# A change to a kernel

A Trainium2 kernel in raw Bass. Each change is traced through the code before it is run; then its result is given, and at the end why.

## The inputs

The reference program's inputs, by name, type and shape:

~~~text
x: float32 [1536, 512]
src: int32 [26112]
dst: int32 [26112]
edge_type_2: int32 [26112]
edge_weight: float32 [26112]
L0_gnn_img_feats: float32 [64, 36, 1024]
L0_gnn_Wf: float32 [512, 256]
L0_gnn_bf: float32 [256]
L0_gnn_Wi: float32 [1024, 256]
L0_gnn_bi: float32 [256]
L0_gnn_Wa: float32 [256, 1]
L0_gnn_ba: float32 [1]
L0_gnn_Wn: float32 [512, 512]
L0_gnn_bn: float32 [512]
L0_gnn_Wim: float32 [1024, 512]
L0_gnn_bim: float32 [512]
L0_gnn_Wap: float32 [1024, 512]
L0_gnn_bap: float32 [512]
L1_gnn_basis1: float32 [30, 512, 512]
L1_gnn_att1: float32 [2, 30]
L1_gnn_gate_w1: float32 [2, 512, 1]
L1_gnn_root1: float32 [512, 512]
L1_gnn_bias1: float32 [512]
L1_gnn_basis2: float32 [30, 512, 512]
L1_gnn_att2: float32 [2, 30]
L1_gnn_gate_w2: float32 [2, 512, 1]
L1_gnn_root2: float32 [512, 512]
L1_gnn_bias2: float32 [512]
L2_gnn_W1: float32 [512, 512]
L2_gnn_b1: float32 [512]
L2_gnn_Ws: float32 [4, 512, 512]
L2_gnn_bs: float32 [4, 512]
L2_gnn_eps: float32 [5]
L3_gnn_weight: float32 [512, 512]
L3_gnn_bias: float32 [512]
~~~

## The kernel

This version passes the check below. Parts that the changes do not touch are left out, as marked.

~~~python
import concourse.bass as bass
from concourse import mybir
from contextlib import ExitStack
F32, F16, BF16 = mybir.dt.float32, mybir.dt.float16, mybir.dt.bfloat16
I32 = mybir.dt.int32
ALU, ACT, AX = mybir.AluOpType, mybir.ActivationFunctionType, mybir.AxisListType
P = 128
N, D = 1536, 512
NT = N // P
E = 26112
ET = E // P
EC = ET + 4
ER = ET // 2
W = 16
NW = N // W
# ... lines 16 to 30 left out
RG, PJ = 36, 256
FAR = 1000.0
def tick(r, i):
    return NT * r + i + 1
def program(nc, ins, out):
    with ExitStack() as ctx:
        def sb(name, shape, dt):
            return ctx.enter_context(nc.sbuf_tensor(name, shape, dt))
        def sem(name):
            return ctx.enter_context(nc.semaphore(name))
        adj = sb("adj", [P, 3, NT, N], F16)
        hs = sb("hs", [P, 2, 2, NT, D], F16)
        xt = sb("xt", [P, NT, 4, P], F32)
        ident = sb("ident", [P, P], F32)
        ident16 = sb("ident16", [P, P], F16)
        psum = ctx.enter_context(nc.psum_tensor("psum", [P, 8, 512], F32))
        hflat = hs[:, :, :, :, :].rearrange("p a b c d -> p (a b c d)")
        wb = sb("wb", [P, 2, 4, D], F32)
        ua = sb("ua", [P, 2, D], F32)
        vt = sb("vt", [P, D], F32)
        ones = sb("ones", [P, P], BF16)
        img_t = sb("img_t", [P, 8, RG], F32)
        one_pad = sb("one_pad", [P, 64], F32)
        wa = sb("wa", [P, 2], F32)
        bcols = sb("bcols", [P, 2, 4], F32)
        pbias = sb("pbias", [P, 2, RG], F32)
        bcol = sb("bcol", [P, 8], F32)
        norm2 = sb("norm2", [P, NT], F32)
# ... lines 59 to 64 stand in the diff
        gates = sb("gates", [P, 2, NT, 2], F32)
        gw = sb("gw", [P, 2, 4, 32], F32)
        attv = sb("attv", [P, 2, 2], F32)
        attc = sb("attc", [P, 2, 2], F32)
        attm = sb("attm", [P, 4], F32)
        attw = sb("attw", [P, 2, 33], F32)
        def part(buf, byte, shape, dt=F32):
            n = 1
            for d in shape:
                n *= d
            v = buf[:, byte // 2:(byte + n * 4) // 2].bitcast(dt)
            if len(shape) == 1:
                return v
            names = "abcd"[:len(shape)]
            return v.rearrange(f"p ({' '.join(names)}) -> p {' '.join(names)}", **{k: n_ for k, n_ in zip(names, shape)})
        H1 = 2 * NT * D * 2
        wt = part(hflat, 0, [4, D])
        wbm = part(hflat, 8192, [4, D])
        wi = part(hflat, 16384, [8, PJ])
        wn_t = part(hflat, 16384, [4, D])
        x_first = part(hflat, H1, [NT, D])
# ... lines 86 to 88 left out
        g2 = part(hflat, H1 + 18432, [D])
        g_t = part(hflat, H1 + 20480, [4, RG])
        att = part(hflat, H1 + 22528, [NT, RG])
        first_st = part(hflat, H1 + 24256, [5, NT])
        moments = first_st[:, 0:2, :].rearrange("p a t -> p (a t)").rearrange("p (t a) -> p t a", a=2)
        img = ua[:, :, :].rearrange("p a n -> p (a n)")
        wf = wb[:, 0, :, 0:PJ]
        X_GROUPS = ((0, 4), (4, 7), (7, NT))
        X_ORDER = (9, 10, 11, 0, 1, 2, 3, 4, 5, 6, 7, 8)
        def x_group(i):
            return 0 if i < 4 else 1 if i < 7 else 2
# ... lines 100 to 106 left out
        squares8 = adj_flat[2][:, 0:8 * D].bitcast(BF16).rearrange("p (c n) -> p c n", c=8)
        squares4 = img.bitcast(BF16).rearrange("p (c n) -> p c n", c=4)
        wim = part(adj_flat[2], 18432, [8, D])
        wb_top = part(adj_flat[2], 18432 + 4096, [4, D])
        bap = part(adj_flat[2], 34816, [D])
# ... lines 112 to 115 left out
        for k, (buf, at0) in base.items():
            kits[k] = dict(xin=part(buf, at0, [2, D]), bb=part(buf, at0 + 4096, [2, D]),
                           mt=part(buf, at0 + 8192, [2, 4, P]), yb=part(buf, at0 + 12288, [2, D]))
        root = part(adj_flat[0], 0, [4, D])
        def squares_of(r):
            v = ua[:, :, :] if r - 1 in NORM_OF else kits[kit_of[r - 1]]["yb"]
            return v.bitcast(BF16)[:, :, 0:D]
        sup = part(hflat, 0, [NT, D])
        aw = part(adj[:, 1:3, :, :].rearrange("p m j n -> p (m j n)"), 0, [NT, N])
        xs_dram = [nc.dram_tensor(f"x{k}_scratch", [N, D], F32, kind="Internal").ap() for k in range(3)]
        as_dram = nc.dram_tensor("as_scratch", [P, NT * N], F16, kind="Internal").ap()
        ts_dram = nc.dram_tensor("ts_scratch", [P, NT * N], F16, kind="Internal").ap()
        wc_dram = [nc.dram_tensor(f"comb{k}_scratch", [8, P, D], F32, kind="Internal").ap() for k in range(2)]
# ... lines 129 to 145 left out
        basis = [flat[:, 0:4 * D * 2].bitcast(F32), lay(4 * D, F32)]
        for m in (1, 2):
            basis.append(adj[:, m, NT - 3:NT, :].rearrange("p j n -> p (j n)")[:, 0:4 * D * 2].bitcast(F32))
# ... lines 149 to 156 left out
        span = lay(2 * 2 * NW, F32, "p (f h w) -> p f h w", f=2, h=2)
        spant = lay(2 * NW, F32, "p (h w) -> p h w", h=2)
        trange = lay(4, F32)
        win16 = lay(NW, F32)
        tileno = lay(4, F32)
        wcol = lay(8, F32)
        wrow = lay(4 * NW, F32, "p (a w) -> p a w", a=4)
        wrow_i = lay(4 * NW, I32, "p (a w) -> p a w", a=4)
# ... lines 165 to 177 left out
        spare = wb[:, :, :, :].rearrange("p a b n -> p (a b n)")[:, 2 * NT * P:2 * NT * P + 2 * D].rearrange("p (k n) -> p k n", k=2)
# ... lines 179 to 199 left out
        weights = {k: sem("in_" + k) for k in ("wf", "wi", "img", "wim", "small", "wn", "wt", "wbm", "bap", "ts_a", "ts_b", "ts_in", "root", "l1a", "l1b", "aw", "att", "as_out", "as_in")}
        gin_in = [sem(f"gin_in{k}") for k in range(6)]
        bias_in = {}
        x_in = [sem(f"x_in{k}") for k in range(NT // 3)]
        tiny = sem("tiny_ready")
        U_BANK = (2, 3, 6)
        x_ps, x_cp, x_sq = sem("x_ps"), sem("x_cp"), sem("x_sq")
        proj_ps, proj_cp = sem("proj_ps"), sem("proj_cp")
        imgt_ps, imgt_cp, ip_ps, pb_ready = sem("imgt_ps"), sem("imgt_cp"), sem("ip_ps"), sem("pbias_ready")
# ... lines 209 to 218 left out
        u_ps, u_hi, u_lo = sem("u_ps"), sem("u_hi"), sem("u_lo")
        shifted = sem("u_shifted")
        acc_ps, acc_read = sem("acc_ps"), sem("acc_read")
# ... lines 222 to 225 left out
        var_ready, std_ready = sem("var_ready"), sem("std_ready")
# ... lines 227 to 248 left out
        def group_of(i):
            return [k for k, (a, b) in enumerate(STD_GROUPS) if a <= i < b][0]
# ... lines 251 to 254 left out
        side, by_window = [], {u: [] for u in range(NW)}
        for u in range(NW):
# ... lines 257 to 260 left out
            if u == NW - 1:
# ... lines 262 to 268 left out
        lot_of = {what: n for n, what in enumerate(side)}
# ... lines 270 to 289 left out
        PACKED = ((NW * MOST) << (FIRST_BITS + STEPS_BITS)) + (ET << STEPS_BITS) + MOST
        def unpack(v):
            why = "packed from values within these bounds"
            return (nc.s_assert_within((v >> STEPS_BITS) & ((1 << FIRST_BITS) - 1), 0, ET - 1, skip_runtime_bounds_check_because=why),
                    nc.s_assert_within(v & ((1 << STEPS_BITS) - 1), 1, MOST, skip_runtime_bounds_check_because=why),
                    nc.s_assert_within(v >> (FIRST_BITS + STEPS_BITS), 0, NW * MOST, skip_runtime_bounds_check_because=why))
        @block.sync
        def _(sp):
            for a, name in enumerate(("src", "dst", "edge_type_2")):
                sp.dma_start(erow_i[0:ER, a, :], ins[name].rearrange("(r e) -> r e", e=256)).then_inc(edges_in, 16)
            sp.dma_start(erow[0:ER, 3, :], ins["edge_weight"].rearrange("(r e) -> r e", e=256)).then_inc(edges_in, 16)
            def load_chunk(n):
                l, c = n // (CH // 2), n % (CH // 2)
                c = c // 2 + 16 * (c % 2)
                sp.dma_start(basis[basis_of(n)][0:120, :], bases[l][:, c * (4 * D):(c + 1) * (4 * D)]).then_inc(basis_in[basis_of(n)], 16)
# ... lines 305 to 324 left out
            def x_load(g):
                a, b = X_GROUPS[g]
                sp.dma_start(x_first[:, a:b, :], ins["x"][P * a:P * b, :].rearrange("(k p) d -> p k d", p=P)).then_inc(x_in[g], 16)
            for n in range(CH):
                l, c = n // (CH // 2), n % (CH // 2)
                lot = lot_of[("basis", l, c)]
                if n == FIRST_SMALL:
                    sp.wait_ge(c_ready, 8)
                if FIRST_SMALL <= n < FIRST_SMALL + N_SMALL:
                    to, of = small[n - FIRST_SMALL]
                    sp.dma_start(to, of, allow_slow_non_contiguous=True).then_inc(weights["small"], 16)
                if follower(n):
                    sp.wait_ge(side_ps, lot + 1)
# ... lines 338 to 340 left out
                if c % 2 == 0:
                    continue
                sp.wait_ge(side_out, side_copied(lot))
# ... lines 344 to 347 left out
            def x_tile(src, i):
                return src[P * i:P * i + P, :]
            x_load(0)
            x_load(1)
            sp.wait_ge(side_ps, len(side))
            sp.wait_ge(typed_summed, BLOCKS)
            sp.dma_start(wf, ins["L0_gnn_Wf"].rearrange("(k p) n -> p k n", p=P)).then_inc(weights["wf"], 16)
            for k in range(4):
                sp.wait_ge(comb_out[k], 64 * 9)
            sp.dma_start(img[0:RG, :], ins["L0_gnn_img_feats"][0]).then_inc(weights["img"], 16)
            sp.dma_start(wi, ins["L0_gnn_Wi"].rearrange("(k p) n -> p k n", p=P)).then_inc(weights["wi"], 16)
            sp.dma_start(wb[:, 1, :, :], ins["L0_gnn_Wn"].rearrange("(k p) n -> p k n", p=P)).then_inc(weights["wn"], 16)
            sp.wait_ge(side_out, side_copied(len(side) - 1))
            sp.dma_start(ts_dram[:, 0:TS_HALF], adj_flat[2][:, 0:TS_HALF]).then_inc(weights["ts_a"], 16)
            wap = ins["L0_gnn_Wap"].rearrange("(h k p) n -> h p k n", h=2, p=P)
            sp.dma_start(wt, wap[0]).then_inc(weights["wt"], 16)
            sp.dma_start(ts_dram[:, TS_HALF:], adj_flat[2][:, TS_HALF:]).then_inc(weights["ts_b"], 16)
            sp.wait_ge(weights["ts_b"], 16)
            sp.dma_start(wim, ins["L0_gnn_Wim"].rearrange("(k p) n -> p k n", p=P)).then_inc(weights["wim"], 16)
            sp.dma_start(wbm, wap[1]).then_inc(weights["wbm"], 16)
# ... lines 368 to 374 stand in the diff
                    if i < NT:
# ... lines 376 to 381 stand in the diff
            def relation(l, t):
                sp.dma_start(wb[:, t, :, :], wc_dram[l][4 * t:4 * t + 4].rearrange("j p o -> p j o")).then_inc(weights["l1" + "ab"[l]], 16)
            def roots(l):
                sp.dma_start(root, ins[f"L1_gnn_root{l + 1}"].rearrange("(k p) n -> p k n", p=P)).then_inc(weights["root"], 16)
            def first_load(i):
                if i >= 2:
                    sp.wait_ge(var_ready, i - 1)
                sp.dma_start(kits[0]["xin"][:, i % 2, :], x_tile(ins["x"], i)).then_inc(res_in[i % 2], 16)
            def first_store(i):
                sp.wait_ge(y_ready, tick(0, i))
                sp.dma_start(x_tile(xs_dram[0], i), kits[0]["yb"][:, i % 2, :]).then_inc(y_out[i % 2], 16)
            def gin_weights(l):
                r = 3 + l
                w_in = ins["L2_gnn_W1"] if l == 0 else ins["L2_gnn_Ws"][l - 1]
                sp.dma_start(wb[:, r % 2, :, :], w_in.rearrange("(k p) n -> p k n", p=P)).then_inc(gin_in[l], 16)
            def gin_bias(l):
                bias((3 + l) % 2, 2, ins["L2_gnn_b1"] if l == 0 else ins["L2_gnn_bs"][l - 1])
            sp.wait_ge(g_ps, 1)
# ... lines 400 to 405 left out
            sp.dma_start(as_dram, adj_flat[0]).then_inc(weights["as_out"], 16)
# ... lines 407 to 414 left out
            for i in range(5, 9):
                first_store(i)
            sp.wait_ge(acc_ps, tick(0, NT - 1))
            sp.wait_ge(weights["as_out"], 16)
            roots(0)
            for l in range(2):
                bias(l, 1, ins[f"L1_gnn_bias{l + 1}"])
            for i in range(9, NT):
                first_store(i)
            for k in range(2):
                sp.wait_ge(y_out[k], 16 * 6)
            sp.wait_ge(t_ps, tick(0, NT - 1))
            sp.dma_start(adj_flat[2], ts_dram).then_inc(weights["ts_in"], 16)
            sp.wait_ge(u_ps, tick(1, NT - 1))
            for t in range(2):
                relation(1, t)
            sp.wait_ge(o_ps, tick(1, NT - 1))
# ... lines 432 to 442 stand in the diff
            sp.dma_start(adj_flat[0], as_dram).then_inc(weights["as_in"], 16)
            sp.dma_start(aw, aw_dram).then_inc(weights["aw"], 16)
            for l in range(2, 5):
                sp.wait_ge(u_ps, tick(1 + l, NT - 1))
                gin_weights(l)
                sp.wait_ge(u_lo, tick(1 + l, NT - 1))
                gin_bias(l)
            sp.wait_ge(u_ps, tick(6, NT - 1))
            sp.dma_start(wb[:, 0, :, :], ins["L3_gnn_weight"].rearrange("(k p) n -> p k n", p=P)).then_inc(gin_in[5], 16)
            sp.wait_ge(u_lo, tick(6, NT - 1))
            bias(0, 2, ins["L3_gnn_bias"])
            norm_tiles(2, 2, xs_dram[1], xs_dram[2])
            norm_tiles(3, 2, xs_dram[2], out)
            for k in range(2):
                sp.wait_ge(y_out[k], 16 * 6 * 4)
        @block.gpsimd
        def _(pool):
            pool.memset(ident[:], 0.0).then_inc(c_ready, 1)
            pool.wait_ge(c_ready, 1)
            pool.affine_select(out=ident[:], in_=ident[:], compare_op=ALU.not_equal, fill=1.0, base=0,
                               pattern=[[-1, P]], channel_multiplier=1).then_inc(c_ready, 1)
            pool.wait_ge(c_ready, 2)
            pool.tensor_copy(pick[0:30, 0:120].rearrange("p (b j) -> p b j", j=4), ident[0:30, 0:30].unsqueeze(2).broadcast_to([30, 30, 4])).then_inc(picked, 1)
            pool.iota(win16, [[W, NW]], base=0, channel_multiplier=0,
# ... lines 467 to 474 left out
            pool.tensor_copy(ident16[:], ident[:])
# ... lines 476 to 493 left out
            for a, by in ((0, REL * TW), (1, REL * AWW)):
                x = pool.tensor_scalar(krel[:, 1, a, :], krel[:, 0, a, :], float(-by), None, ALU.add)
# ... lines 496 to 503 left out
        def _(dve):
            n_dve = [0]
            def step(ins_):
                n_dve[0] += 1
                ins_.then_inc(dve_done, 1)
                dve.wait_ge(dve_done, n_dve[0])
# ... lines 510 to 516 left out
            step(dve.tensor_tensor(erow[0:ER, 1, :], erow[0:ER, 1, :], erow[0:ER, 2, :], ALU.add))
            dve.scalar_tensor_tensor(erow[0:ER, 1, :], erow_d[0:ER, :], float(2 * NT), erow[0:ER, 1, :], ALU.mult, ALU.add)
            dve.scalar_tensor_tensor(erow[0:ER, 2, :], erow_d[0:ER, :], float(NT), erow[0:ER, 2, :], ALU.mult, ALU.add).then_inc(erow_ready, 1)
# ... lines 520 to 522 left out
            step(dve.tensor_scalar(trange[0:ER, 0:2], trange[0:ER, 0:2], float(-W), None, ALU.add))
# ... lines 524 to 544 left out
            for f in range(2):
                v = psum[0:NW, 2 + f, 0:2 * ER]
                x = dve.tensor_reduce(wcol[0:NW, f:f + 1], v, AX.X, ALU.max)
            step(x)
            step(dve.tensor_scalar(wcol[0:NW, 2:3], wcol[0:NW, 0:1], -1.0, FAR, ALU.mult, ALU.add))
            step(dve.tensor_scalar(wcol[0:NW, 2:3], wcol[0:NW, 2:3], float(ET - 1), None, ALU.min))
            step(dve.tensor_tensor(wcol[0:NW, 3:4], wcol[0:NW, 1:2], wcol[0:NW, 2:3], ALU.subtract))
            dve.tensor_scalar(wcol[0:NW, 3:4], wcol[0:NW, 3:4], float(1 - STEP), 1.0, ALU.add, ALU.max).then_inc(wcol_ready, 1)
# ... lines 553 to 555 left out
            step(dve.tensor_reduce(attm[0:120, :], ident[0:120, 0:120].rearrange("p (b j) -> p j b", j=4), AX.X, ALU.add))
# ... lines 557 to 561 left out
            v = psum[0:1, 4, 0:2 * NW].rearrange("p (a w) -> p a w", a=2)
            step(dve.tensor_copy(wrow_i[0:1, 0:2, :], v))
            step(dve.tensor_copy(wrow[0:1, 0:2, :], wrow_i[0:1, 0:2, :]))
            step(dve.tensor_tensor_scan(wrow[0:1, 2, :], wrow[0:1, 1, :], wrow[0:1, 1, :], 0.0, ALU.add, ALU.bypass))
# ... lines 566 to 574 left out
            def sum_types(s):
                for k in range(RING):
                    dve.wait_ge(*evicted(PER * s + PER - 1 - k))
                dve.tensor_tensor(adj[:, 0, :, P * s:P * s + P], typed[:, s % 2, 0, :, :], typed[:, s % 2, 1, :, :], ALU.add).then_inc(typed_summed, 1)
# ... lines 579 to 586 left out
            for w in range(NW):
# ... lines 588 to 593 left out
                if w + 1 < NW:
# ... lines 595 to 600 left out
                if w + 1 < NW:
# ... lines 602 to 605 left out
            for n, i in enumerate(X_ORDER):
                if i == 6:
                    dve.wait_ge(row_out, 16 * (NT + 1))
                dve.wait_ge(x_ps, n + 1)
                dve.tensor_copy(xt[:, i, :, :].rearrange("p k n -> p (k n)"), psum[:, 4 + n % 4, :]).then_inc(x_cp, 1)
# ... lines 611 to 618 left out
            dve.wait_ge(imgt_ps, 1)
            dve.tensor_copy(img_t[:, :, :].rearrange("p k r -> p (k r)"), psum[:, 2, 0:8 * RG]).then_inc(imgt_cp, 1)
# ... lines 621 to 623 left out
            dve.tensor_copy(g2[0:RG, 0:PJ], psum[0:RG, 3, 0:PJ]).then_inc(ip_cp, 1)
            wn_turned((0, 1))
            dve.wait_ge(weights["small"], 16 * N_SMALL)
            dve.wait_ge(ipt_ps, 1)
            for h in range(2):
                x = dve.tensor_scalar(pbias[:, h, :], psum[:, 3, PJ + RG * h:PJ + RG * h + RG], bcol[:, 2 + h:3 + h], bcol[:, h:h + 1], ALU.add, ALU.add)
# ... lines 630 to 634 left out
            def column_max(bank, n_slots):
                seen[0] += 4 * n_slots
                dve.wait_ge(sq_used, seen[0])
                dve.tensor_reduce(scl[:, 3:4], psum[:, bank:bank + n_slots, :].rearrange("p b c -> p (b c)"), AX.X, ALU.max).then_inc(col_read, 1)
# ... lines 639 to 641 left out
            def scale(bound2=None, bias_ap=None):
# ... lines 643 to 651 left out
                if bias_ap is not None:
                    step(dve.tensor_reduce(scl[:, 7:8], bias_ap, AX.X, ALU.max, apply_absolute_value=True))
                    step(dve.tensor_scalar(scl[:, 7:8], scl[:, 7:8], scl[:, 7:8], 4.0, ALU.mult, ALU.mult))
                    step(dve.tensor_tensor(scl[:, 6:7], scl[:, 6:7], scl[:, 7:8], ALU.add))
                step(dve.tensor_scalar(scl[:, 6:7], scl[:, 6:7], 1e-30, 1e38, ALU.max, ALU.min))
                step(dve.tensor_scalar(scl_i[:, 0:1], scl[:, 6:7].bitcast(I32), 23, None, ALU.logical_shift_right))
                step(dve.tensor_scalar(scl_i[:, 0:1], scl_i[:, 0:1], 1.0, None, ALU.add))
                step(dve.tensor_scalar(scl_i[:, 0:1], scl_i[:, 0:1], 1, None, ALU.logical_shift_right))
                step(dve.tensor_scalar(scl_i[:, 1:2], scl_i[:, 0:1], 49.0, None, ALU.add))
                step(dve.tensor_scalar(scl_i[:, 0:1], scl_i[:, 0:1], -1.0, 205.0, ALU.mult, ALU.add))
# ... lines 662 to 665 left out
            def norm_end(n, i, k, st, y):
                kit = kits[k]
                dve.wait_ge(std_ready, std_tick(n, i))
                step(dve.reciprocal(st[:, 9:10], st[:, 8:9]))
                if tick(n, i) > 2:
                    t = NT * n + i
                    dve.wait_ge(y_out[i % 2], 16 * (t // 2))
                if n < 3 and i >= 2:
                    dve.wait_ge(t_ps, tick(R_OF[n], i - 2))
                dve.tensor_scalar(kit["yb"][:, i % 2, :], y, st[:, 6:7], st[:, 9:10], ALU.subtract, ALU.mult).then_inc(y_ready, 1)
                dve.wait_ge(y_ready, tick(n, i))
            kit = kits[0]
            n_halves = [0]
            def softmax_turn(c):
                dve.wait_ge(halves_used, 9 * c + 9)
                dve.tensor_scalar(logit_t[:, 512 * c:512 * c + 512], psum[:, LOGIT[c], :], bcol[:, 4:5], None, ALU.add).then_inc(lt_ready, 1)
# ... lines 682 to 688 left out
            def softmax_end(c):
                mine = att[:, 4 * c:4 * c + 4, :]
                dve.wait_ge(exp_ready, c + 1)
                step(dve.tensor_reduce(sm[:, 1, 4 * c:4 * c + 4], mine, AX.X, ALU.add))
                step(dve.reciprocal(sm[:, 1, 4 * c:4 * c + 4], sm[:, 1, 4 * c:4 * c + 4]))
                dve.tensor_tensor(mine, mine, sm[:, 1, 4 * c:4 * c + 4].unsqueeze(2).broadcast_to([P, 4, RG]), ALU.mult).then_inc(att_ready, 1)
            def softmax_back(c):
                dve.wait_ge(att_ps, c + 1)
                dve.tensor_copy(att_t[0:RG, 512 * c:512 * c + 512], psum[0:RG, LOGIT[c], :]).then_inc(att_cp, 1)
            def halves():
# ... lines 699 to 709 left out
                for v in halves_at[n % 2]:
                    groups = v.shape[1]
                    x = dve.scalar_tensor_tensor(v, second[:, g:g + groups, :], wa[:, 1:2], v, ALU.mult, ALU.add)
# ... lines 713 to 728 left out
            halves()
            folded(0)
            folded(1)
            halves()
            folded(2)
            halves()
            folded(3)
            dve.wait_ge(ct_ps, 1)
            dve.tensor_copy(vt[:, :], psum[:, 1, :]).then_inc(ct_ready, 1)
            halves()
            dve.wait_ge(g_ps, 1)
            dve.tensor_copy(g2[0:RG, :], psum[0:RG, 3, :]).then_inc(g_cp, 1)
            folded(4)
            dve.wait_ge(gt_ps, 1)
            for q in range(4):
                x = dve.tensor_scalar(g_t[:, q, :], psum[:, 3, RG * q:RG * q + RG], bcols[:, 1, q:q + 1], None, ALU.add)
            x.then_inc(gt_ready, 1)
            halves()
# ... lines 747 to 749 left out
            scale(None, vt[:, :])
            folded(6)
            halves()
            dve.wait_ge(weights["bap"], 16)
            dve.wait_ge(g2_ps, 1)
            dve.tensor_tensor(g2[0:RG, :], psum[0:RG, 1, :], bap[0:RG, :], ALU.add).then_inc(g2_ready, 1)
            folded(7)
            for i in range(NT):
                if i % 2 == 0:
                    halves()
# ... lines 760 to 762 left out
                dve.tensor_tensor(ua[:, i % 2, :], psum[:, U0_BANK[i % 4], :], vt[:, :], ALU.add).then_inc(shifted, 1)
                dve.wait_ge(shifted, i + 1)
                dve.tensor_scalar(hs[:, 0, 0, i, :], ua[:, i % 2, :], scl[:, 0:1], None, ALU.mult).then_inc(u_hi, 1)
                dve.wait_ge(u_hi, i + 1)
# ... lines 767 to 773 left out
            for i in range(NT):
                halves()
                if i == 3:
                    softmax_turn(1)
                dve.wait_ge(acc_ps, i + 1)
                dve.tensor_scalar(ua[:, i % 2, :], psum[:, i % 2, :], scl[:, 1:2], None, ALU.mult).then_inc(acc_read, 1)
# ... lines 780 to 785 left out
                halves()
# ... lines 787 to 789 left out
                dve.wait_ge(acc_read, i + 1)
                dve.wait_ge(o_ps, i + 1)
                dve.tensor_tensor(row, psum[:, 4 + i % 2, :], ua[:, i % 2, :], ALU.add).then_inc(o_read, 1)
                dve.wait_ge(o_read, i + 1)
                dve.wait_ge(res_in[i % 2], 16 * (i // 2 + 1))
                step(dve.scalar_tensor_tensor(row, row, 0.0, kit["xin"][:, i % 2, :], ALU.max, ALU.add))
                step(dve.bn_stats(lnst[:, i % 2, 0:6], row))
                dve.bn_aggr(moments[:, i, :], lnst[:, i % 2, 0:6]).then_inc(var_ready, 1)
                dve.wait_ge(var_ready, i + 1)
# ... lines 799 to 806 left out
            def layernorm(n, i, k, y):
                st = lnst[:, i % 2, :]
                step(dve.bn_stats(st[:, 0:6], y))
                dve.bn_aggr(st[:, 6:8], st[:, 0:6]).then_inc(var_ready, 1)
                norm_end(n, i, k, st, y)
            kit = kits[1]
            for l in range(2):
# ... lines 814 to 818 left out
                for i in range(NT):
                    dve.wait_ge(u_hi, tick(r, i))
# ... lines 821 to 825 left out
                for i in range(NT):
                    dve.wait_ge(o_ps, tick(r, i))
                    dve.tensor_tensor(vt[:, :], psum[:, 4 + i % 2, :], kit["bb"][:, l, :], ALU.add).then_inc(o_read, 1)
                    dve.wait_ge(o_read, tick(r, i))
                    dve.wait_ge(acc_ps, tick(r, i))
                    if l == 0:
# ... lines 832 to 834 left out
                        dve.scalar_tensor_tensor(ua[:, i % 2, :], psum[:, i % 2, :], scl[:, 1:2], vt[:, :], ALU.mult, ALU.add).then_inc(acc_read, 1)
                        dve.wait_ge(acc_read, tick(r, i))
                        next_column_max(i, r + 1)
                    else:
                        dve.scalar_tensor_tensor(vt[:, :], psum[:, i % 2, :], scl[:, 1:2], vt[:, :], ALU.mult, ALU.add).then_inc(acc_read, 1)
                        dve.wait_ge(acc_read, tick(r, i))
                        t = NT + i
                        dve.wait_ge(res_in[i % 2], 16 * (t // 2 + 1))
                        step(dve.tensor_tensor(vt[:, :], vt[:, :], kit["xin"][:, i % 2, :], ALU.add))
                        layernorm(1, i, 1, vt[:, :])
# ... lines 845 to 847 left out
            kit = kits[2]
            def own(i):
                return xt[:, i, :, :].rearrange("p k n -> p (k n)")
            def log_softmax_end(i):
                v, st = kit["yb"][:, i % 2, :], lnst[:, i % 2, :]
# ... lines 853 to 858 left out
                step(dve.scalar_tensor_tensor(v, ua[:, i % 2, :], sml[:, i % 2, 3:4], kit["xin"][:, i % 2, :], ALU.add, ALU.add))
                step(dve.bn_stats(st[:, 0:6], v))
                dve.bn_aggr(st[:, 6:8], st[:, 0:6]).then_inc(var_ready, 1)
            def normed(i):
                v, st = kit["yb"][:, i % 2, :], lnst[:, i % 2, :]
                dve.wait_ge(std_ready, std_tick(2, i))
                step(dve.tensor_scalar(st[:, 10:11], st[:, 7:8], 1e-5, st[:, 9:10], ALU.add, ALU.mult))
                step(dve.tensor_scalar(st[:, 10:11], st[:, 10:11], st[:, 9:10], -0.5, ALU.mult, ALU.mult))
                step(dve.tensor_scalar(st[:, 9:10], st[:, 10:11], 1.5, st[:, 9:10], ALU.add, ALU.mult))
                dve.tensor_scalar(v, v, st[:, 6:7], st[:, 9:10], ALU.subtract, ALU.mult).then_inc(y_ready, 1)
            for l in range(5):
# ... lines 870 to 872 left out
                step(dve.tensor_scalar(scl[:, 2:3], epsc[:, l:l + 1], 1.0, None, ALU.add))
                dve.wait_ge(bb_in[r % 2], 16 * BB_COUNT[r])
                for i in range(NT):
                    dve.wait_ge(u_hi, tick(r, i))
                    dve.scalar_tensor_tensor(own(i), psum[:, U_BANK[i % 3], :], scl[:, 2:3], kit["bb"][:, r % 2, :], ALU.mult, ALU.add)
                    step(dve.scalar_tensor_tensor(vt[:, :], psum[:, U_BANK[i % 3], :], scl[:, 0:1], hs[:, 0, 0, i, :], ALU.mult, ALU.subtract))
                    dve.tensor_scalar(hs[:, 0, 1, i, :], vt[:, :], LO_BY, None, ALU.mult).then_inc(u_lo, 1)
                    dve.wait_ge(u_lo, tick(r, i))
                for i in range(NT):
                    dve.wait_ge(acc_ps, tick(r, i))
                    step(dve.scalar_tensor_tensor(vt[:, :], psum[:, i % 2, :], scl[:, 1:2], own(i), ALU.mult, ALU.add))
                    if i >= 2 and l < 4:
                        dve.wait_ge(t_ps, tick(r, i - 2))
                        dve.wait_ge(v_ready, tick(V_OF[r], i - 2))
                    dve.scalar_tensor_tensor(ua[:, i % 2, :], psum[:, 4 + i % 2, :], scl[:, 7:8], vt[:, :], ALU.mult, ALU.add).then_inc(acc_read, 1)
                    dve.wait_ge(acc_read, tick(r, i))
                    if l == 4:
                        step(dve.tensor_scalar(ua[:, i % 2, :], ua[:, i % 2, :], 0.0, None, ALU.max))
                        dve.tensor_reduce(sml[:, i % 2, 0:1], ua[:, i % 2, :], AX.X, ALU.max, negate=True).then_inc(lsm_neg, 1)
                        if i >= 2:
                            normed(i - 2)
                        if i:
                            log_softmax_end(i - 1)
                    next_column_max(i, r + 1)
                if l == 4:
                    normed(NT - 2)
                    log_softmax_end(NT - 1)
                    normed(NT - 1)
                if l < 4:
# ... lines 902 to 914 stand in the diff
                act.dma_start(attv[0:30, l, :], ins[f"L1_gnn_att{l + 1}"].rearrange("t b -> b t"), allow_slow_non_contiguous=True).then_inc(weights["att"], 16)
            act.wait_ge(ranges_ready, 1)
            def side_lot(n, kind, a, q):
                if not leaves(n):
                    return
                bank = psum[:, bank_of(n), :]
                act.wait_ge(side_ps, n + 1)
                if kind == "basis":
                    m = (a * (CH // 2) + q) // 2
                    act.wait_ge(comb_out[m % 4], 64 * (m // 4 + 1))
                    act.activation(mixed[m % 4], bank, ACT.Copy).then_inc(side_out, 1)
                elif q == 1:
                    for t in range(2):
                        x = act.activation(adj[:, 1 + t, a, (1 - t) * 1024:(1 - t) * 1024 + 512],
                                           bank.bitcast(F16)[:, t * 512:t * 512 + 512], ACT.Copy)
                    x.then_inc(side_out, 1)
                elif q < 3:
                    act.activation(adj[:, 1 + q // 2, a, q // 2 * 512:q // 2 * 512 + 1024],
                                   bank.bitcast(F16), ACT.Copy).then_inc(side_out, 1)
                else:
                    if q == 3:
                        act.wait_ge(row_out, 16 * (a + 1))
                    act.activation(aw_row[:, 512 * (q - 3):512 * (q - 2)], bank, ACT.Copy).then_inc(side_out, 1)
# ... lines 938 to 945 left out
            following = act.value_load(wrow_i[0:1, 2, 0:1], min_val=1, max_val=NW * MOST)
            for w in range(NW):
                s, u, b = w // PER, w % PER, w % RING
                through = following
                if w + 1 < NW:
                    following = act.value_load(wrow_i[0:1, 2, w + 1:w + 2], min_val=1, max_val=NW * MOST)
# ... lines 952 to 959 left out
                if w % REL == REL - 1 and w // REL + 2 < NW // REL:
                    move_keys(w // REL + 2)
                for lot in by_window[w]:
                    side_lot(*lot)
            n_act = [0]
            def step(ins_):
                n_act[0] += 1
                ins_.then_inc(act_done, 1)
                act.wait_ge(act_done, n_act[0])
            for n, i in enumerate(X_ORDER):
                act.wait_ge(x_in[x_group(i)], 16)
                if n:
                    act.wait_ge(x_sq, n)
                act.activation(vt[:, :], x_first[:, i, :], ACT.Square, accum_out=norm2[:, i:i + 1]).then_inc(x_sq, 1)
# ... lines 974 to 983 left out
            def next_colnorms(r, i):
                c = 2 * (i - 5)
                if 0 <= c < CHUNKS_OF[r]:
                    if c == 0:
                        act.wait_ge(weights["l1" + "ab"[r - 1]] if r < 3 else gin_in[r - 3], 32 if r < 3 else 16)
                    colnorms(0 if r < 3 else r % 2, (c, c + 1), squares_of(r))
            act.wait_ge(pb_ready, 1)
            act.wait_ge(weights["ts_a"], 16)
# ... lines 992 to 1011 left out
            act.wait_ge(weights["l1a"], 32)
            for c in range(8):
                act.activation(squares8[:, c, :], wb[:, c // 4, c % 4, :], ACT.Square).then_inc(sq_ready, 1)
            def first_std(k):
                a, b = STD_GROUPS[k]
                act.wait_ge(var_ready, b)
# ... lines 1018 to 1037 left out
            def std(n, i):
                act.wait_ge(var_ready, tick(n, i))
                act.activation(lnst[:, i % 2, 8:9], lnst[:, i % 2, 7:8], ACT.Sqrt, bias=bcol[:, 5:6]).then_inc(std_ready, 1)
            def rstd(i):
                st = lnst[:, i % 2, :]
                act.wait_ge(var_ready, tick(2, i))
                step(act.activation(st[:, 8:9], st[:, 7:8], ACT.Ln, bias=bcol[:, 5:6]))
                act.activation(st[:, 9:10], st[:, 8:9], ACT.Exp, scale=-0.5).then_inc(std_ready, 1)
            def relu(r, i):
                act.wait_ge(acc_read, tick(r, i))
# ... lines 1048 to 1051 left out
            def u_hi_tile(r, i):
# ... lines 1053 to 1055 left out
                if r < 8:
                    act.activation(hs[:, 0, 0, i, :], psum[:, U_BANK[i % 3], :], ACT.Copy, scale=scl[:, 0:1]).then_inc(u_hi, 1)
                else:
                    act.activation(sup[:, i, :], psum[:, U_BANK[i % 3], :], ACT.Copy).then_inc(u_hi, 1)
            SOON = 2
            for l in range(2):
                r = 1 + l
                act.wait_ge(gate_ps, l + 1)
                act.activation(vt[0:96, :], psum[0:96, 6, :], ACT.Copy).then_inc(gate_cp, 1)
# ... lines 1065 to 1070 left out
                for i in range(NT):
# ... lines 1072 to 1074 left out
                    x.then_inc(u_hi, 1)
# ... lines 1076 to 1086 left out
            for l in range(5):
# ... lines 1088 to 1092 left out
                for i in range(NT):
                    if l < 4:
# ... lines 1095 to 1097 left out
                        continue
# ... lines 1099 to 1123 left out
        def _(pe):
# ... lines 1125 to 1127 left out
            for a in range(4):
                for h in range(2):
                    c = 256 * (a % 2) + ER * h
                    x = pe.transpose(psum[:, a // 2, c:c + ER], erow[0:ER, a, P * h:P * h + P], ident[0:ER, 0:ER])
            x.then_inc(ecol_ps, 1)
            pe.wait_ge(span_ready, 4)
            for f in range(2):
                for h in range(2):
                    x = pe.transpose(psum[0:NW, 2 + f, ER * h:ER * h + ER], span[0:ER, f, h, :], ident[0:ER, 0:ER])
            x.then_inc(spant_ps, 1)
            pe.wait_ge(picked, 1)
            pe.wait_ge(weights["att"], 32)
            pe.matmul(psum[0:120, 5, 0:4], pick[0:30, 0:120], attv[0:30, :, :].rearrange("p l t -> p (l t)"), start=True, stop=True).then_inc(att_all, 1)
            pe.wait_ge(wcol_ready, 1)
            for f in range(2):
                x = pe.matmul(psum[0:1, 4, NW * f:NW * f + NW], wcol[0:NW, 2 + f:3 + f], ident[0:NW, 0:NW], start=True, stop=True)
# ... lines 1144 to 1147 left out
            def side_lot(n, kind, a, q):
                bank = psum[:, bank_of(n), :]
                if last_in_bank(n) is not None:
                    pe.wait_ge(side_out, side_copied(last_in_bank(n)))
                if kind == "basis":
                    c, h = a * (CH // 2) + q, q % 2
                    pe.wait_ge(basis_in[basis_of(c)], 16 * nth_of(c))
                    for v in range(4):
                        x = pe.matmul(bank[32 * v:32 * v + 32, :], attw[0:120, a, 1 - h:33 - h], basis[basis_of(c)][0:120, D * v:D * v + D], start=h == 0, stop=h == 1, skip_group_check=True)
                else:
                    if q == 0:
                        for k in range(RING):
                            pe.wait_ge(*evicted(PER * a + PER - 1 - k))
                    if q < 3:
                        for m in range(8):
                            t, j = divmod(8 * q + m, NT)
                            x = pe.transpose(bank.bitcast(F16)[:, P * m:P * m + P], typed[:, a % 2, t, j, :], ident16[:])
                    else:
# ... lines 1166 to 1171 stand in the diff
                pe.matmul(win[b][:, 0, 0:TW], onehot_s16[k], onehot_t[k], start=first, stop=True, skip_group_check=True)
                pe.matmul(win[b][:, 1, 0:AWW], onehot_s[k], onehot_w[k], start=first, stop=True, skip_group_check=True).then_inc(onehot_free[k], 1)
            for w in range(NW):
                b = w % RING
                pe.wait_ge(win_free[b], w // RING + 1)
                one, two = static_slots(w)
                pe.wait_ge(onehot_ready[one], w // 2 + 1)
                counts(b, one, True)
                pe.wait_ge(onehot_ready[two], w // 2 + 1)
                counts(b, two, False)
                _, steps, before = unpack(window(w))
                with pe.Fori(0, steps) as q:
                    pe.wait_ge(onehot_ready[LOOPED], before + q + 1)
# ... lines 1185 to 1202 stand in the diff
                    pe.wait_ge(proj_cp, 2)
                for h in range(2):
# ... lines 1205 to 1210 stand in the diff
                        pe.wait_ge(wnt_cp, q - 1)
                    for k in range(4):
                        x = pe.transpose(psum[:, 6 + q % 2, P * k:P * k + P], wb[:, 1, k, P * q:P * q + P], ident[:])
                    x.then_inc(wnt_ps, 1)
            pe.wait_ge(weights["wf"], 16)
            projected(0)
            pe.wait_ge(imgt_cp, 1)
            pe.wait_ge(weights["wi"], 16)
            for k in range(8):
                x = pe.matmul(psum[0:RG, 3, 0:PJ], img_t[:, k, :], wi[:, k, :], start=k == 0, stop=k == 7)
            x.then_inc(ip_ps, 1)
            pe.wait_ge(weights["wn"], 16)
            pe.wait_ge(x_cp, NT)
            wn_turned((0, 1))
            pe.wait_ge(ip_cp, 1)
            for h in range(2):
                x = pe.transpose(psum[:, 3, PJ + RG * h:PJ + RG * h + RG], g2[0:RG, P * h:P * h + P], ident[0:RG, 0:RG])
# ... lines 1228 to 1232 left out
            def colnorms(bank, chunks, squares):
                for c in chunks:
                    seen[0] += 1
                    pe.wait_ge(sq_ready, seen[0])
                    pe.matmul(psum[:, bank + c // 4, :], ones[:], squares[:, c % squares.shape[1], :], start=c % 4 == 0, stop=c % 4 == 3).then_inc(sq_used, 1)
            def rows(bank, i, w, first=True, last=True):
                for k in range(4):
                    x = pe.matmul(psum[:, bank, :], xt[:, i, k, :], w[:, k, :], start=first and k == 0, stop=last and k == 3)
                return x
            def aggregate(r, i, mats, between=None):
                n = 0
                for t, m in enumerate(mats):
                    for j in range(NT):
                        if i == 0 and t == 0:
                            pe.wait_ge(u_hi, tick(r, j))
# ... lines 1248 to 1253 left out
                        if n == 2 * NT * len(mats):
                            x.then_inc(acc_ps, 1)
                        if between:
                            between(j)
            def back(i):
                for k in range(4):
                    x = pe.transpose(psum[:, 7, P * k:P * k + P], src_t(i)[:, P * k:P * k + P], ident[:])
# ... lines 1261 to 1265 left out
            def all_gates(l):
# ... lines 1267 to 1272 left out
                for q in range(4):
                    x = pe.transpose(psum[:, 7, 96 * q:96 * q + 96], vt[0:96, P * q:P * q + P], ident[0:96, 0:96])
                x.then_inc(gate_t, 1)
            def u_tile(r, i):
# ... lines 1277 to 1279 left out
                if i == 1 and r <= 2:
                    pe.wait_ge(acc_read, tick(r - 1, NT - 1))
# ... lines 1282 to 1290 left out
                else:
                    if i == 0:
                        pe.wait_ge(gin_in[r - 3], 16)
                    if i >= 3:
                        pe.wait_ge(u_lo if r < 8 else u_hi, tick(r, i - 3))
                    rows(U_BANK[i % 3], i, wb[:, r % 2, :, :]).then_inc(u_ps, 1)
            n_dots = [0]
            def softmax_turn(c):
                pe.wait_ge(lt_ready, c + 1)
                for k in range(4):
                    x = pe.transpose(psum[:, LOGIT[c], P * k:P * k + P], logit_t[:, 512 * c + P * k:512 * c + P * k + P], ident[:])
                x.then_inc(ln_ps, 1)
            def softmax_back(c):
                pe.wait_ge(att_ready, c + 1)
                for k in range(4):
                    x = pe.transpose(psum[0:RG, LOGIT[c], P * k:P * k + P], att[:, 4 * c + k, :], ident[:])
# ... lines 1307 to 1332 left out
            pe.wait_ge(weights["wt"], 16)
# ... lines 1334 to 1340 left out
            pe.wait_ge(weights["small"], 16 * N_SMALL)
# ... lines 1342 to 1346 left out
            pe.wait_ge(weights["wim"], 16)
            pe.wait_ge(pb_ready, 1)
            for c in range(8):
                x = pe.matmul(psum[0:RG, 3, :], img_t[:, c, :], wim[:, c, :], start=c == 0, stop=c == 7)
            x.then_inc(g_ps, 1)
            pe.wait_ge(weights["wbm"], 16)
# ... lines 1353 to 1355 left out
            for k in range(4):
                x = pe.transpose(psum[:, 3, RG * k:RG * k + RG], g2[0:RG, P * k:P * k + P], ident[0:RG, 0:RG])
# ... lines 1358 to 1363 left out
            for k in range(4):
                pe.matmul(psum[0:RG, 1, :], g_t[:, k, :], wt[:, k, :], start=k == 0, stop=False)
            for k in range(4):
                x = pe.matmul(psum[0:RG, 1, :], bcols[:, 0, k:k + 1].broadcast_to([P, RG]), wbm[:, k, :], start=False, stop=k == 3)
# ... lines 1368 to 1381 left out
            def turned_back(j):
# ... lines 1383 to 1385 left out
                for k in range(4):
                    x = pe.transpose(psum[:, 6 + j % 2, P * k:P * k + P], kits[0]["yb"][:, j % 2, P * k:P * k + P], ident[:])
                x.then_inc(t_ps, 1)
            for i in range(NT):
                if i >= 2:
                    pe.wait_ge(acc_read, tick(0, i - 2))
# ... lines 1392 to 1403 left out
                pe.matmul(psum[:, 4 + i % 2, :], att_t[0:RG, P * i:P * i + P], g2[0:RG, :], start=False, stop=True).then_inc(o_ps, 1)
# ... lines 1405 to 1412 left out
            def finish(r, i, src, ready):
# ... lines 1414 to 1423 left out
                for k in range(4):
                    x = pe.transpose(psum[:, 7, P * k:P * k + P], src[:, i % 2, P * k:P * k + P], ident[:])
                x.then_inc(t_ps, 1)
                next_colnorms(r + 1, i)
            for l in range(2):
# ... lines 1429 to 1431 left out
                if l == 0:
                    pe.wait_ge(weights["ts_in"], 16)
                pe.wait_ge(weights["root"], 16 * (l + 1))
                src, ready = (ua, relu_ready) if l == 0 else (kits[1]["yb"], y_ready)
                for i in range(NT + 1):
                    if i < NT:
                        pe.wait_ge(acc_read, tick(r, i - 2))
# ... lines 1439 to 1443 left out
                    if i:
                        finish(r, i - 1, src, ready)
            for l in range(5):
                r = 3 + l
                for i in range(3, NT):
                    u_tile(r, i)
                if l == 0:
                    pe.wait_ge(weights["as_in"], 16)
                src, ready = (ua, relu_ready) if l < 4 else (kits[2]["yb"], y_ready)
                late = 3 if l == 4 else 1
                for i in range(NT + late):
                    if i < NT:
                        pe.wait_ge(acc_read, tick(r, i - 2))
                        aggregate(r, i, [0])
                    if i >= late:
                        finish(r, i - late, src, ready)
            r = 8
            for i in range(3, NT):
                u_tile(r, i)
# ... lines 1463 to 1473 stand in the diff
    from concourse.bass_utils import run_bass_kernel_spmd
    nc = bacc.Bacc("TRN2", target_bir_lowering=False, num_devices=1)
    arrays, aps = {}, {}
    for name, a in inputs.items():
        a = np.ascontiguousarray(a)
        arrays[f"in_{name}"] = a
        aps[name] = nc.dram_tensor(f"in_{name}", a.shape, mybir.dt.from_np(a.dtype), kind="ExternalInput").ap()
    out = nc.dram_tensor("out", [N, D], F32, kind="ExternalOutput").ap()
    program(nc, aps, out)
    r = run_bass_kernel_spmd(nc, [arrays], core_ids=[0])
    return r.results[0]["out"]
~~~

## The check

Each version is built for the chip and then run in the instruction-level simulator with its race detector on. The run must end, and the outputs must be finite and agree with the reference within bounds. A version can fail by a data race, a semaphore race, a deadlock, NaN or inf, wrong values, a read of memory that it has not written, or a refusal by the build. The simulator fills memory that was never written with NaN and refuses most reads of bytes that still belong to an earlier tile.

## Change 1, to the kernel above

~~~diff
--- before.py
+++ after.py
@@ -59,6 +59,7 @@
         sm = sb("sm", [P, 2, NT], F32)
         sml = sb("sml", [P, 2, 8], F32)
         lnst = sb("lnst", [P, 2, 12], F32)
+        last_st = sb("last_st", [P, 12], F32)
         scl = sb("scl", [P, 8], F32)
         scl_i = sb("scl_i", [P, 2], I32)
         epsc = sb("epsc", [P, 8], F32)
@@ -368,7 +369,7 @@
             sp.dma_start(bap[0:RG, :], ins["L0_gnn_bap"].unsqueeze(0).broadcast_to([RG, D])).then_inc(weights["bap"], 16)
             def bias(slot, k, of):
                 sp.dma_start(kits[k]["bb"][:, slot, :], of.unsqueeze(0).broadcast_to([P, D])).then_inc(bb_in[slot], 16)
-            def norm_tiles(n, k, src, dst, early=None):
+            def norm_tiles(n, k, src, dst, early=None, late=None):
                 for i in range(NT + 2):
                     if i == 2 and early:
                         early()
@@ -376,6 +377,8 @@
                         if i >= 2:
                             sp.wait_ge(var_ready, tick(n, i - 2))
                         sp.dma_start(kits[k]["xin"][:, i % 2, :], x_tile(src, i)).then_inc(res_in[i % 2], 16)
+                    if i == NT + 1 and late:
+                        late()
                     if i >= 2:
                         sp.wait_ge(y_ready, tick(n, i - 2))
                         sp.dma_start(x_tile(dst, i - 2), kits[k]["yb"][:, i % 2, :]).then_inc(y_out[i % 2], 16)
@@ -432,11 +435,12 @@
             roots(1)
             sp.wait_ge(u_ps, tick(2, NT - 1))
             gin_weights(0)
-            norm_tiles(1, 1, xs_dram[0], xs_dram[1])
+            def gin_biases():
+                sp.wait_ge(acc_ps, tick(2, NT - 1))
+                gin_bias(0)
+                gin_bias(1)
+            norm_tiles(1, 1, xs_dram[0], xs_dram[1], late=gin_biases)
             gin_weights(1)
-            sp.wait_ge(acc_ps, tick(2, NT - 1))
-            gin_bias(0)
-            gin_bias(1)
             for k in range(2):
                 sp.wait_ge(y_out[k], 16 * 12)
             sp.wait_ge(t_ps, tick(2, NT - 1))
@@ -902,13 +906,25 @@
                     dve.wait_ge(v_ready, tick(V_OF[r], NT - 1))
             dve.wait_ge(bb_in[0], 16 * BB_COUNT[8])
             for i in range(NT):
-                dve.wait_ge(acc_ps, tick(8, i))
-                dve.tensor_tensor(vt[:, :], psum[:, i % 2, :], kit["bb"][:, 0, :], ALU.add).then_inc(acc_read, 1)
-                dve.wait_ge(acc_read, tick(8, i))
                 t = 3 * NT + i
+                xin = kit["xin"][:, i % 2, :]
                 dve.wait_ge(res_in[i % 2], 16 * (t // 2 + 1))
-                step(dve.tensor_tensor(vt[:, :], vt[:, :], kit["xin"][:, i % 2, :], ALU.add))
-                layernorm(3, i, 2, vt[:, :])
+                step(dve.tensor_tensor(xin, xin, kit["bb"][:, 0, :], ALU.add))
+                if i < NT - 1:
+                    dve.wait_ge(acc_ps, tick(8, i))
+                    dve.tensor_tensor(vt[:, :], psum[:, i % 2, :], xin, ALU.add).then_inc(acc_read, 1)
+                    dve.wait_ge(acc_read, tick(8, i))
+                    layernorm(3, i, 2, vt[:, :])
+                    continue
+                for h in range(2):
+                    part_of = slice(D // 2 * h, D // 2 * h + D // 2)
+                    dve.wait_ge(acc_ps, tick(8, i) + h)
+                    dve.tensor_tensor(vt[:, part_of], psum[:, i % 2, part_of], xin[:, part_of], ALU.add).then_inc(acc_read, 1)
+                    dve.wait_ge(acc_read, tick(8, i) + h)
+                    step(dve.bn_stats(last_st[:, 6 * h:6 * h + 6], vt[:, part_of]))
+                st = lnst[:, i % 2, :]
+                dve.bn_aggr(st[:, 6:8], last_st[:, :]).then_inc(var_ready, 1)
+                norm_end(3, i, 2, st, vt[:, :])
         @block.scalar
         def _(act):
             for l in range(2):
@@ -1166,6 +1182,15 @@
                         for m in range(4):
                             x = pe.transpose(bank[:, P * m:P * m + P], aw_stage[:, a % 2, 4 * (q - 3) + m, :], ident[:])
                 x.then_inc(side_ps, 1)
+            X_SOON = 2
+            def x_turn(n):
+                i = X_ORDER[n]
+                pe.wait_ge(x_in[x_group(i)], 16)
+                if n >= 4:
+                    pe.wait_ge(x_cp, n - 3)
+                for k in range(4):
+                    x = pe.transpose(psum[:, 4 + n % 4, P * k:P * k + P], x_first[:, i, P * k:P * k + P], ident[:])
+                x.then_inc(x_ps, 1)
             def window(w):
                 return pe.value_load(wrow_i[0:1, 0, w:w + 1], min_val=0, max_val=PACKED)
             def counts(b, k, first):
@@ -1185,18 +1210,16 @@
                     counts(b, LOOPED, False)
                 for lot in by_window[w]:
                     side_lot(*lot)
+                    if w == NW - 1 and lot[3] in (1, 2):
+                        x_turn(lot[3] - 1)
             pe.wait_ge(side_out, side_copied(len(side) - 1))
-            for n, i in enumerate(X_ORDER):
-                pe.wait_ge(x_in[x_group(i)], 16)
-                if n >= 4:
-                    pe.wait_ge(x_cp, n - 3)
-                for k in range(4):
-                    x = pe.transpose(psum[:, 4 + n % 4, P * k:P * k + P], x_first[:, i, P * k:P * k + P], ident[:])
-                x.then_inc(x_ps, 1)
-            pe.wait_ge(weights["img"], 16)
-            for k in range(8):
-                x = pe.transpose(psum[:, 2, RG * k:RG * k + RG], img[0:RG, P * k:P * k + P], ident[0:RG, 0:RG])
-            x.then_inc(imgt_ps, 1)
+            for n in range(X_SOON, NT):
+                x_turn(n)
+            def image_turned():
+                pe.wait_ge(weights["img"], 16)
+                for k in range(8):
+                    x = pe.transpose(psum[:, 2, RG * k:RG * k + RG], img[0:RG, P * k:P * k + P], ident[0:RG, 0:RG])
+                x.then_inc(imgt_ps, 1)
             def projected(c):
                 pe.wait_ge(x_cp, NT if c else 7)
                 if c == 2:
@@ -1205,6 +1228,8 @@
                     for k in range(4):
                         x = pe.matmul(psum[:, PROJ_BANK[c] + h, :].rearrange("p (a n) -> p a n", a=4), wf[:, k, P * h:P * h + P], xt[:, 4 * c:4 * c + 4, k, :], start=k == 0, stop=k == 3)
                     x.then_inc(proj_ps, 1)
+                    if c == 0 and h == 0:
+                        image_turned()
             def wn_turned(ks):
                 for q in ks:
                     if q >= 2:
@@ -1463,11 +1488,13 @@
             pe.wait_ge(weights["aw"], 16)
             for i in range(NT):
                 pe.wait_ge(acc_read, tick(r, i - 2))
-                for j in range(NT):
-                    if i == 0:
-                        pe.wait_ge(u_hi, tick(r, j))
-                    x = pe.matmul(psum[:, i % 2, :], aw[:, j, P * i:P * i + P], sup[:, j, :], start=j == 0, stop=j == NT - 1)
-                x.then_inc(acc_ps, 1)
+                halves = (slice(0, D),) if i < NT - 1 else (slice(0, D // 2), slice(D // 2, D))
+                for part_of in halves:
+                    for j in range(NT):
+                        if i == 0:
+                            pe.wait_ge(u_hi, tick(r, j))
+                        x = pe.matmul(psum[:, i % 2, part_of], aw[:, j, P * i:P * i + P], sup[:, j, part_of], start=j == 0, stop=j == NT - 1)
+                    x.then_inc(acc_ps, 1)
 def kernel(**inputs):
     import numpy as np
     import concourse.bacc as bacc
~~~

### Trace

1. The hunks, in order.
- H1: new SBUF tensor `last_st` [P, 12] F32.
- H2: `norm_tiles` gains the argument `late`.
- H3: `late()` is called at `i == NT + 1`, before the last `y_ready` wait and store.
- H4: the wait `acc_ps >= tick(2, NT - 1)` with `gin_bias(0)` and `gin_bias(1)` moves into `late`; touches `kits[2]["bb"]`, `bb_in`.
- H5: DVE round 8 adds the bias into `xin` first; tile 11 is read from `psum[:, 1, :]` in two halves, with `bn_stats` into `last_st`; touches `acc_ps`, `acc_read`, `res_in`, `var_ready`.
- H6: `X_SOON = 2` and `x_turn(n)`, banks `4 + n % 4`, `x_in`, `x_cp`, `x_ps`.
- H7: `x_turn(0)` and `x_turn(1)` run inside the last window's side lots; the image transposes become `image_turned()`, bank 2, `imgt_ps`.
- H8: `image_turned()` is called after `projected(0)`, `h == 0`.
- H9: PE round 8 splits tile 11 into two column halves of bank 1, each incrementing `acc_ps`.

2. H1. 48 bytes a partition; growth is small. Are the bytes written before being read? `bn_stats` writes `last_st[:, 0:6]` and `[:, 6:12]`, each inside `step`, which waits on `dve_done` before `bn_aggr` reads `last_st[:, :]`. Both halves are covered and ordered.

3. H2 to H4. tick(2, 11) = 36. In `norm_tiles(1, ...)` the loop runs i = 0..13; at i = 13, `late()` waits `acc_ps >= 36`, issues two bias DMAs, then waits `y_ready >= tick(1, 11) = 24`. Can this wait deadlock? `acc_ps` 36 is PE's aggregate of tile 11 in round 2, and needs `acc_read >= tick(2, 9)`. DVE reaches that read after `norm_end` of tile 8, which needs stores up to tile 6; SP issued those by i = 8. The store of tile 11 already depends on `acc_ps` 36 through DVE, so no cycle is added.

4. H4, the bias writes. The guard `acc_ps >= 36` is kept. Before, the writes also followed `y_ready >= 24`; now they can land while DVE works on tile 11 of round 2 in `kits[1]`. Does `kits[2]["bb"]` overlap a `kits[1]` buffer? The `base` table is left out. `bb_in` counts are unchanged, and DVE waits `16 * BB_COUNT[r]` before each read. `gin_weights(1)` now follows the biases and touches `wb` and `gin_in` only.

5. H5, the bias add. DVE writes `xin` after `res_in[i % 2] >= 16 * (t // 2 + 1)`: t = 36 gives 304, t = 47 gives 384, unchanged. Is the write ordered against the next load into the slot? SP waits `var_ready >= tick(3, i - 2)` before loading tile i; that increment sits on `bn_aggr`, after the stepped add and the `acc_read` wait of tile i - 2. The reload therefore follows both the write and the read. `kit["bb"][:, 0, :]` is read after `dve.wait_ge(bb_in[0], 16 * BB_COUNT[8])`. The sum psum + (xin + bb) differs only by rounding. Both inputs of the add are SBUF from partition 0, and the second add has one PSUM input, which is legal.

6. H5 and H9, tiles 0..10. tick(8, i) = 97 + i. PE waits `acc_read >= tick(8, i - 2)`, writes the whole bank `i % 2`, and increments `acc_ps` once: 97 at i = 0, 102 at i = 5, 107 at i = 10. DVE waits the same values. While DVE reads bank `i % 2`, PE writes the other bank, and returns only after `acc_read` reaches tick(8, i). No shared bank on these trips.

7. H5 and H9, tile 11, counts. PE waits `acc_read >= 106`, issues 12 matmuls into `psum[:, 1, 0:256]`, increments to 108, issues 12 into `psum[:, 1, 256:512]`, increments to 109. DVE waits 108 at h = 0 and 109 at h = 1; `acc_read` goes to 108 and 109, matching its own waits. Does the second `start=True` spoil the first half? The Trainium skill, "PSUM — Partial Sum Buffer", states that the first matmul clears the written-bits over the bank but leaves data. The first group is complete by then, and the second group's start overwrites its own columns. Values stay right.

8. H5 and H9, tile 11, the bank. Bank 1 is 512 fp32 columns, so both halves lie in one 2 KiB bank, on all four quadrants. At `acc_ps` = 108 DVE runs `dve.tensor_tensor(vt[:, part_of], psum[:, i % 2, part_of], xin[:, part_of], ALU.add)` on columns 0..255. Does anything hold PE's second group back until that read ends? Between `x.then_inc(acc_ps, 1)` and the next `pe.matmul` stands only `if i == 0: pe.wait_ge(u_hi, ...)`, false at i = 11. The single `acc_read` wait, 106, precedes both halves. Does anything hold DVE until the second group ends? Its wait at h = 0 is 108, not 109. So a DVE read of bank 1 and 12 PE writes to bank 1 have no order in either direction. The same skill page states that a TensorE write and a VectorE read on one bank and quadrant collide even at disjoint columns, and that guards go by bank, not address. The increment that releases DVE is also the point where PE begins the second group, so the accesses overlap in time. This is a PSUM bank conflict.

9. H6 and H7, early `x_turn`. `lot[3]` is `q`; the test does not look at `kind`. If the last window holds one lot with q = 1 and one with q = 2, `x_ps` counts 1, 2, then 3..12 from `range(2, 12)`, matching `dve.wait_ge(x_ps, n + 1)`. The content of `by_window[95]` is left out. X_ORDER[0] = 9 and X_ORDER[1] = 10 are in group 2, so PE waits `x_in[2]`; `x_load(2)` is not among the printed calls. `x_load(0)` and `x_load(1)` precede `sp.wait_ge(side_ps, len(side))`; a load of group 2 after that wait would deadlock, but its place is left out.

10. H7, banks 4 and 5. These transposes now precede `pe.wait_ge(side_out, side_copied(len(side) - 1))`. Do side lots or `win` still use those banks? `bank_of` and `win` are left out. The printed early uses, `psum[0:1, 4, ...]` and `psum[0:120, 5, 0:4]`, feed `wrow_i` and `attw` at the start; `window(w)` loads from `wrow_i`. No printed line shows a clash.

11. H8. PE: `projected(0)` waits `x_cp >= 7`, writes `PROJ_BANK[0]`, then transposes into bank 2 and increments `imgt_ps`; DVE copies bank 2 while PE writes `PROJ_BANK[0] + 1`. `PROJ_BANK` is left out, so a clash with bank 2 cannot be settled. `pe.wait_ge(imgt_cp, 1)` follows `projected(0)`, and `weights["img"]` is still awaited. DVE lines 611 to 618, before `dve.wait_ge(imgt_ps, 1)`, are left out; a wait there for `proj_ps` up to 2 is still met, since PE finishes `projected(0)` without `imgt_cp`.

12. Weighing. Steps 2 to 7 close on printed lines. Steps 4, 9, 10 and 11 leave points that rest on omitted definitions and show no fault in printed code. Step 8 shows a fault on printed lines alone: the DVE read of `psum[:, 1, 0:256]` at `acc_ps` 108 is unordered against PE's matmuls into `psum[:, 1, 256:512]`, on every schedule. The bytes are disjoint, so the outcome turns on the check counting a shared bank, which the failure list names. The forecast is a data race as a PSUM bank conflict on the last tile of round 8.

Verdict before the run: it fails with a data race (chance of passing: 33 in 100).

### Result

The version failed with a data race.

~~~text
PsumBankConflict: PSUM bank conflict (core 0): DVE READ(psum) and the earlier PE WRITE(psum) both use PSUM bank 1, partitions 0-31, and nothing orders them: the earlier instruction is PE instruction #5767 and engine DVE is only synchronized with PE instructions through #5757.
Prior Instruction I-26642 :  PE Matmult out=[dt.float32@psum_set+768:[[4096, 128], [1, 256]]] in=[dt.float32@hs_set+4864:[[12288, 128], [1, 256]], dt.float32@adj_set+24448:[[27648, 128], [1, 128]]] start_tensor_calc=False stop_tensor_calc=False tile_size=(128, 128) tile_position=(0, 0) 
Current Instruction I-14089 : DVE TensorTensor wait:S[acc_ps]>=108 out=[dt.float32@vt_set:[[512, 128], [1, 256]]] in=[dt.float32@psum_set+512:[[4096, 128], [1, 256]], dt.float32@hs_set+6656:[[12288, 128], [1, 256]]] op=AluOpType.add  update:S[acc_read]++1
~~~

## Trying a fix

Step 8 found it: PE instruction #5767 writes `psum_set+768`, beyond #5757, through which DVE is synchronized at `S[acc_ps]>=108`; DVE reads `psum_set+512`, the same bank 1. The second half needs its own idle bank; another wait would take away the overlap the change seeks.

~~~diff
--- before.py
+++ after.py
@@ -920,5 +920,5 @@
                     part_of = slice(D // 2 * h, D // 2 * h + D // 2)
                     dve.wait_ge(acc_ps, tick(8, i) + h)
-                    dve.tensor_tensor(vt[:, part_of], psum[:, i % 2, part_of], xin[:, part_of], ALU.add).then_inc(acc_read, 1)
+                    dve.tensor_tensor(vt[:, part_of], psum[:, U_BANK[0] if h else i % 2, part_of], xin[:, part_of], ALU.add).then_inc(acc_read, 1)
                     dve.wait_ge(acc_read, tick(8, i) + h)
                     step(dve.bn_stats(last_st[:, 6 * h:6 * h + 6], vt[:, part_of]))
@@ -1490,9 +1490,10 @@
                 pe.wait_ge(acc_read, tick(r, i - 2))
                 halves = (slice(0, D),) if i < NT - 1 else (slice(0, D // 2), slice(D // 2, D))
-                for part_of in halves:
+                for h, part_of in enumerate(halves):
+                    bank = U_BANK[0] if h else i % 2
                     for j in range(NT):
                         if i == 0:
                             pe.wait_ge(u_hi, tick(r, j))
-                        x = pe.matmul(psum[:, i % 2, part_of], aw[:, j, P * i:P * i + P], sup[:, j, part_of], start=j == 0, stop=j == NT - 1)
+                        x = pe.matmul(psum[:, bank, part_of], aw[:, j, P * i:P * i + P], sup[:, j, part_of], start=j == 0, stop=j == NT - 1)
                     x.then_inc(acc_ps, 1)
 def kernel(**inputs):
~~~

The second half goes to bank 2, whose round 8 reads ended before `u_hi` reached 108, which PE awaited at tile 0; `acc_read` 106 covers DVE's earlier reads. DVE reads it at `acc_ps` 109. Counts and space stay unchanged. The remaining risk is a left-out use of bank 2, or a later fault in the split statistics; both look small. Chance of passing: 91 in 100.

The patched version passed the check.

The run confirms that a second bank for the second half removes the conflict; it was not run on a chip. The patch cures the fault: PE writes bank 2 while DVE reads bank 1, with no wait added and the overlap kept. It gives up only the idleness of bank 2 at the end. No other printed place needs mending. The early `x_turn`, `image_turned()` and `late` were not tested alone.

## Why change 1 failed

By the Trainium skill, "PSUM — Partial Sum Buffer", a TensorE write and a VectorE read on one bank and quadrant collide even at disjoint columns. In the passing kernel `acc_ps` rose only after the whole bank was written, and PE returned to it only after `acc_read`. On a chip, by that page, overlap raises `PSUM_COLLISION` (status 1004) and readers mostly get wrong data; not run.

The trace in hindsight. Step 8 decided it, and it holds. Step 12 errs twice without changing the forecast: it says that steps 2 to 7 close on printed lines, though step 4 rests on the left-out `base` table, and it says that the failure list names a shared bank, though that list names a data race and no shared bank. The trace named no second fault. Steps 4, 9, 10 and 11 rested on left-out lines (`base`, `by_window`, the place of `x_load(2)`, `bank_of`, `win`, `PROJ_BANK`). The patched version keeps those lines and passed, so the check found no deadlock or bank clash there.

To carry over. When a PSUM output is split into column halves so that VectorE reads one half while TensorE still accumulates the other, check that the halves lie in different banks, or that the read waits for the last matmul into that bank, or that the other half's matmuls wait for the read. Unordered accesses to disjoint columns of one bank and quadrant can still collide.
